# One-hot tiles for the edge-count matmul: both operands built on the scalar engine in one shared ring

A Trainium2 kernel in raw Bass, reviewed for correctness before it was run.

## The reference

~~~python
import numpy as np
import jax
import jax.numpy as jnp
def _softmax(x, axis=-1):
    return jax.nn.softmax(x, axis=axis)
def _gelu(x):
    return jax.nn.gelu(x, approximate=True)
def _silu(x):
    return jax.nn.silu(x)
def _sigmoid(x):
    return jax.nn.sigmoid(x)
def _layernorm(x, axis=-1, eps=1e-05):
    m = jnp.mean(x, axis=axis, keepdims=True)
    v = jnp.var(x, axis=axis, keepdims=True)
    return (x - m) / jnp.sqrt(v + eps)
def _scatter_add(tgt, idx, src, axis=0):
    return tgt.at[idx].add(src)
def _segment_sum(src, seg, n):
    return jax.ops.segment_sum(src, seg, n)
kernel_name = 'mk_gps_d1_gnn_r32_877eb1'
def setup_inputs(seed: int=0):
    np.random.seed(seed)
    _w = jnp.asarray
    def _rec_inputs():
        import jax
        import jax.numpy as jnp
        _gk = jax.random.key(seed)
        x = -0.000364 + 1 * jax.random.normal(jax.random.fold_in(_gk, 1), (625, 768), jnp.float32)
        _s = jax.random.randint(jax.random.fold_in(_gk, 2), (5000,), 0, 625, jnp.int32)
        _d = jax.random.randint(jax.random.fold_in(_gk, 3), (5000,), 0, 625, jnp.int32)
        _loop = jnp.arange(625, dtype=jnp.int32)
        src = jnp.concatenate([_s, _d, _loop])
        dst = jnp.concatenate([_d, _s, _loop])
        _o = jnp.argsort(dst, stable=True)
        src = src[_o]
        dst = dst[_o]
        return (x, src, dst)
    x, src, dst = _rec_inputs()
    def _L0_gnn_setup():
        import jax, jax.numpy as jnp
        import numpy as np
        N, E, DIM, HEADS = (625, 10000, 768, 8)
        HD = DIM // HEADS
        EPS = 1e-05
        def layer_norm(x, w, b):
            mu = jnp.mean(x, axis=-1, keepdims=True)
            var = jnp.var(x, axis=-1, keepdims=True)
            return (x - mu) * jax.lax.rsqrt(var + EPS) * w + b
        def gatv2(x, src, dst, Ws, bs, Wd, bd, attn):
            H, D = attn.shape
            fs = (x @ Ws + bs).reshape(-1, H, D)
            fd = (x @ Wd + bd).reshape(-1, H, D)
            e = jax.nn.leaky_relu(fs[src] + fd[dst], 0.2)
            logits = jnp.einsum('ehd,hd->eh', e, attn)
            m = jax.ops.segment_max(logits, dst, num_segments=N)
            ex = jnp.exp(logits - m[dst])
            denom = jax.ops.segment_sum(ex, dst, num_segments=N)
            alpha = ex / denom[dst]
            out = jax.ops.segment_sum(alpha[:, :, None] * fs[src], dst, num_segments=N)
            return jax.nn.elu(out)
        key = jax.random.key(seed)
        ks = jax.random.split(key, 10)
        s = 1.0 / np.sqrt(DIM)
        return {'x': jax.random.normal(ks[0], (N, DIM), jnp.float32), 'src': jax.random.randint(ks[1], (E,), 0, N, jnp.int32), 'dst': jax.random.randint(ks[2], (E,), 0, N, jnp.int32), 'W1s': jax.random.normal(ks[3], (DIM, DIM), jnp.float32) * s, 'b1s': jnp.zeros((DIM,), jnp.float32), 'W1d': jax.random.normal(ks[4], (DIM, DIM), jnp.float32) * s, 'b1d': jnp.zeros((DIM,), jnp.float32), 'attn1': jax.random.normal(ks[5], (HEADS, HD), jnp.float32) * s, 'ln1_w': jnp.ones((DIM,), jnp.float32), 'ln1_b': jnp.zeros((DIM,), jnp.float32), 'Wos': jax.random.normal(ks[6], (DIM, DIM), jnp.float32) * s, 'bos': jnp.zeros((DIM,), jnp.float32), 'Wod': jax.random.normal(ks[7], (DIM, DIM), jnp.float32) * s, 'bod': jnp.zeros((DIM,), jnp.float32), 'attno': jax.random.normal(ks[8], (1, DIM), jnp.float32) * s, 'lno_w': jnp.ones((DIM,), jnp.float32), 'lno_b': jnp.zeros((DIM,), jnp.float32)}
    _L0_gnn_all = _L0_gnn_setup()
    _L0_gnn_in = {k: v for k, v in _L0_gnn_all.items() if k in ('W1s', 'b1s', 'W1d', 'b1d', 'attn1', 'ln1_w', 'ln1_b', 'Wos', 'bos', 'Wod', 'bod', 'attno', 'lno_w', 'lno_b')}
    del _L0_gnn_all
    def _L0_mix_setup():
        import jax, jax.numpy as jnp
        import numpy as np
        import math
        EPS = 0.001
        def _relu_features(t, proj_mat):
            ratio = 1.0 / math.sqrt(float(proj_mat.shape[0]))
            z = ratio * jnp.einsum('blhd,md->blhm', t, proj_mat)
            return jax.nn.relu(z) + EPS
        key = jax.random.key(seed)
        ks = jax.random.split(key, 6)
        B, L, DIM = (8, 128, 768)
        H, D, M = (12, 64, 256)
        x = jax.random.normal(ks[0], (B, L, DIM), dtype=jnp.float32)
        qkv_w = jax.random.normal(ks[1], (3 * DIM, DIM), dtype=jnp.float32) * DIM ** (-0.5)
        qkv_b = jnp.zeros((3 * DIM,), dtype=jnp.float32)
        proj_w = jax.random.normal(ks[2], (DIM, DIM), dtype=jnp.float32) * DIM ** (-0.5)
        proj_b = jnp.zeros((DIM,), dtype=jnp.float32)
        blocks = []
        for i in range(M // D):
            g = jax.random.normal(ks[3 + 0] if False else jax.random.fold_in(ks[3], i), (D, D), dtype=jnp.float32)
            q, _ = jnp.linalg.qr(g)
            blocks.append(q.T)
        pm = jnp.concatenate(blocks, axis=0)
        mult = jnp.linalg.norm(jax.random.normal(ks[4], (M, D), dtype=jnp.float32), axis=1)
        proj_mat = mult[:, None] * pm
        return {'x': x, 'qkv_w': qkv_w, 'qkv_b': qkv_b, 'proj_w': proj_w, 'proj_b': proj_b, 'proj_mat': proj_mat}
    _L0_mix_all = _L0_mix_setup()
    _L0_mix_in = {k: v for k, v in _L0_mix_all.items() if k in ('qkv_w', 'qkv_b', 'proj_w', 'proj_b', 'proj_mat')}
    del _L0_mix_all
    def _L0_ffn_setup():
        import jax, jax.numpy as jnp
        import numpy as np
        from jax import lax
        DIM = 768
        INTER = 512
        E = 8
        G = 4
        TOPK_G = 2
        TOPK = 2
        ROUTE_SCALE = 1.0
        def _gate(x2, gate_weight, gate_bias):
            T = x2.shape[0]
            scores = jax.nn.sigmoid(x2 @ gate_weight.T)
            s = scores + gate_bias
            sv = s.reshape(T, G, E // G)
            top2, _ = lax.top_k(sv, 2)
            group_scores = top2.sum(-1)
            _, gidx = lax.top_k(group_scores, TOPK_G)
            gmask = jnp.zeros((T, G), bool).at[jnp.arange(T)[:, None], gidx].set(True)
            masked = jnp.where(gmask[:, :, None], sv, -jnp.inf).reshape(T, E)
            _, idx = lax.top_k(masked, TOPK)
            w = jnp.take_along_axis(scores, idx, axis=1)
            w = w / (w.sum(-1, keepdims=True) + 1e-06) * ROUTE_SCALE
            return (w, idx)
        key = jax.random.key(seed)
        ks = jax.random.split(key, 9)
        s = 1.0 / np.sqrt(DIM)
        si = 1.0 / np.sqrt(INTER)
        return {'x': jax.random.normal(ks[0], (4, 128, DIM), jnp.float32), 'gate_weight': jax.random.uniform(ks[1], (E, DIM), jnp.float32, -s, s), 'gate_bias': jnp.zeros((E,), jnp.float32), 'w1': jax.random.uniform(ks[2], (E, INTER, DIM), jnp.float32, -s, s), 'w2': jax.random.uniform(ks[3], (E, DIM, INTER), jnp.float32, -si, si), 'w3': jax.random.uniform(ks[4], (E, INTER, DIM), jnp.float32, -s, s), 'sw1': jax.random.uniform(ks[5], (INTER, DIM), jnp.float32, -s, s), 'sw2': jax.random.uniform(ks[6], (DIM, INTER), jnp.float32, -si, si), 'sw3': jax.random.uniform(ks[7], (INTER, DIM), jnp.float32, -s, s)}
    _L0_ffn_all = _L0_ffn_setup()
    _L0_ffn_in = {k: v for k, v in _L0_ffn_all.items() if k in ('gate_weight', 'gate_bias', 'w1', 'w2', 'w3', 'sw1', 'sw2', 'sw3')}
    del _L0_ffn_all
    return {'x': x, 'src': src, 'dst': dst, 'L0_gnn_W1s': _L0_gnn_in['W1s'], 'L0_gnn_b1s': _L0_gnn_in['b1s'], 'L0_gnn_W1d': _L0_gnn_in['W1d'], 'L0_gnn_b1d': _L0_gnn_in['b1d'], 'L0_gnn_attn1': _L0_gnn_in['attn1'], 'L0_gnn_ln1_w': _L0_gnn_in['ln1_w'], 'L0_gnn_ln1_b': _L0_gnn_in['ln1_b'], 'L0_gnn_Wos': _L0_gnn_in['Wos'], 'L0_gnn_bos': _L0_gnn_in['bos'], 'L0_gnn_Wod': _L0_gnn_in['Wod'], 'L0_gnn_bod': _L0_gnn_in['bod'], 'L0_gnn_attno': _L0_gnn_in['attno'], 'L0_gnn_lno_w': _L0_gnn_in['lno_w'], 'L0_gnn_lno_b': _L0_gnn_in['lno_b'], 'L0_mix_qkv_w': _L0_mix_in['qkv_w'], 'L0_mix_qkv_b': _L0_mix_in['qkv_b'], 'L0_mix_proj_w': _L0_mix_in['proj_w'], 'L0_mix_proj_b': _L0_mix_in['proj_b'], 'L0_mix_proj_mat': _L0_mix_in['proj_mat'], 'L0_ffn_gate_weight': _L0_ffn_in['gate_weight'], 'L0_ffn_gate_bias': _L0_ffn_in['gate_bias'], 'L0_ffn_w1': _L0_ffn_in['w1'], 'L0_ffn_w2': _L0_ffn_in['w2'], 'L0_ffn_w3': _L0_ffn_in['w3'], 'L0_ffn_sw1': _L0_ffn_in['sw1'], 'L0_ffn_sw2': _L0_ffn_in['sw2'], 'L0_ffn_sw3': _L0_ffn_in['sw3']}
def reference(x, src, dst, L0_gnn_W1s, L0_gnn_b1s, L0_gnn_W1d, L0_gnn_b1d, L0_gnn_attn1, L0_gnn_ln1_w, L0_gnn_ln1_b, L0_gnn_Wos, L0_gnn_bos, L0_gnn_Wod, L0_gnn_bod, L0_gnn_attno, L0_gnn_lno_w, L0_gnn_lno_b, L0_mix_qkv_w, L0_mix_qkv_b, L0_mix_proj_w, L0_mix_proj_b, L0_mix_proj_mat, L0_ffn_gate_weight, L0_ffn_gate_bias, L0_ffn_w1, L0_ffn_w2, L0_ffn_w3, L0_ffn_sw1, L0_ffn_sw2, L0_ffn_sw3):
    import jax
    import jax.numpy as jnp
    def _L0_gnn_ref(x, src, dst, W1s, b1s, W1d, b1d, attn1, ln1_w, ln1_b, Wos, bos, Wod, bod, attno, lno_w, lno_b):
        import jax, jax.numpy as jnp
        import numpy as np
        N, E, DIM, HEADS = (625, 10000, 768, 8)
        HD = DIM // HEADS
        EPS = 1e-05
        def layer_norm(x, w, b):
            mu = jnp.mean(x, axis=-1, keepdims=True)
            var = jnp.var(x, axis=-1, keepdims=True)
            return (x - mu) * jax.lax.rsqrt(var + EPS) * w + b
        def gatv2(x, src, dst, Ws, bs, Wd, bd, attn):
            H, D = attn.shape
            fs = (x @ Ws + bs).reshape(-1, H, D)
            fd = (x @ Wd + bd).reshape(-1, H, D)
            e = jax.nn.leaky_relu(fs[src] + fd[dst], 0.2)
            logits = jnp.einsum('ehd,hd->eh', e, attn)
            m = jax.ops.segment_max(logits, dst, num_segments=N)
            ex = jnp.exp(logits - m[dst])
            denom = jax.ops.segment_sum(ex, dst, num_segments=N)
            alpha = ex / denom[dst]
            out = jax.ops.segment_sum(alpha[:, :, None] * fs[src], dst, num_segments=N)
            return jax.nn.elu(out)
        h = gatv2(x, src, dst, W1s, b1s, W1d, b1d, attn1).reshape(N, DIM)
        h = layer_norm(h + x, ln1_w, ln1_b)
        out = gatv2(h, src, dst, Wos, bos, Wod, bod, attno).reshape(N, DIM)
        return layer_norm(out, lno_w, lno_b)
    def _L0_mix_ref(x, qkv_w, qkv_b, proj_w, proj_b, proj_mat):
        import jax, jax.numpy as jnp
        import numpy as np
        import math
        EPS = 0.001
        def _relu_features(t, proj_mat):
            ratio = 1.0 / math.sqrt(float(proj_mat.shape[0]))
            z = ratio * jnp.einsum('blhd,md->blhm', t, proj_mat)
            return jax.nn.relu(z) + EPS
        B, L, DIM = x.shape
        H = 12
        D = DIM // H
        qkv = x @ qkv_w.T + qkv_b
        qkv = qkv.reshape(B, L, 3, H, D)
        q, k, v = (qkv[:, :, 0], qkv[:, :, 1], qkv[:, :, 2])
        q_p = _relu_features(q, proj_mat)
        k_p = _relu_features(k, proj_mat)
        kv = jnp.einsum('blhm,blhd->bhmd', k_p, v)
        k_sum = k_p.sum(axis=1)
        num = jnp.einsum('blhm,bhmd->blhd', q_p, kv)
        den = jnp.einsum('blhm,bhm->blh', q_p, k_sum)
        out = num / den[..., None]
        out = out.reshape(B, L, DIM)
        return out @ proj_w.T + proj_b
    def _L0_ffn_ref(x, gate_weight, gate_bias, w1, w2, w3, sw1, sw2, sw3):
        import jax, jax.numpy as jnp
        import numpy as np
        from jax import lax
        DIM = 768
        INTER = 512
        E = 8
        G = 4
        TOPK_G = 2
        TOPK = 2
        ROUTE_SCALE = 1.0
        def _gate(x2, gate_weight, gate_bias):
            T = x2.shape[0]
            scores = jax.nn.sigmoid(x2 @ gate_weight.T)
            s = scores + gate_bias
            sv = s.reshape(T, G, E // G)
            top2, _ = lax.top_k(sv, 2)
            group_scores = top2.sum(-1)
            _, gidx = lax.top_k(group_scores, TOPK_G)
            gmask = jnp.zeros((T, G), bool).at[jnp.arange(T)[:, None], gidx].set(True)
            masked = jnp.where(gmask[:, :, None], sv, -jnp.inf).reshape(T, E)
            _, idx = lax.top_k(masked, TOPK)
            w = jnp.take_along_axis(scores, idx, axis=1)
            w = w / (w.sum(-1, keepdims=True) + 1e-06) * ROUTE_SCALE
            return (w, idx)
        B, S, D = x.shape
        x2 = x.reshape(-1, D)
        T = x2.shape[0]
        weights, indices = _gate(x2, gate_weight, gate_bias)
        cw = jnp.zeros((T, E), x.dtype).at[jnp.arange(T)[:, None], indices].add(weights)
        h1 = jnp.einsum('td,eid->tei', x2, w1)
        h3 = jnp.einsum('td,eid->tei', x2, w3)
        h = jax.nn.silu(h1) * h3
        y = jnp.einsum('tei,edi,te->td', h, w2, cw)
        z = jax.nn.silu(x2 @ sw1.T) * (x2 @ sw3.T) @ sw2.T
        return (y + z).reshape(B, S, D)
    xn = _layernorm(x, axis=-1)
    x = x + _L0_gnn_ref(xn, src, dst, L0_gnn_W1s, L0_gnn_b1s, L0_gnn_W1d, L0_gnn_b1d, L0_gnn_attn1, L0_gnn_ln1_w, L0_gnn_ln1_b, L0_gnn_Wos, L0_gnn_bos, L0_gnn_Wod, L0_gnn_bod, L0_gnn_attno, L0_gnn_lno_w, L0_gnn_lno_b) + _L0_mix_ref(xn[None], L0_mix_qkv_w, L0_mix_qkv_b, L0_mix_proj_w, L0_mix_proj_b, L0_mix_proj_mat)[0]
    x = x + _L0_ffn_ref(_layernorm(x, axis=-1)[None], L0_ffn_gate_weight, L0_ffn_gate_bias, L0_ffn_w1, L0_ffn_w2, L0_ffn_w3, L0_ffn_sw1, L0_ffn_sw2, L0_ffn_sw3)[0]
    return x
_drawn_inputs = setup_inputs
def setup_inputs(seed=0):
    import zlib
    import numpy as np
    out = dict(_drawn_inputs(seed))
    spreads = {'L0_gnn_b1s': (0.0, 0.1),
     'L0_gnn_b1d': (0.0, 0.8),
     'L0_gnn_ln1_w': (1.0, 0.2),
     'L0_gnn_ln1_b': (0.0, 0.1),
     'L0_gnn_bos': (0.0, 0.1),
     'L0_gnn_bod': (0.0, 0.447),
     'L0_gnn_lno_w': (1.0, 0.2),
     'L0_gnn_lno_b': (0.0, 0.1),
     'L0_mix_qkv_b': (0.0, 0.1),
     'L0_mix_proj_b': (0.0, 0.1),
     'L0_ffn_gate_bias': (0.0, 0.1)}
    factors = {'L0_gnn_W1d': 3.216, 'L0_mix_proj_mat': 8.0}
    for name, (base, spread) in spreads.items():
        noise = np.random.default_rng([zlib.crc32(name.encode()), seed]).standard_normal(out[name].shape)
        drawn = base * np.exp(spread * noise) if base else spread * noise
        out[name] = jnp.asarray(drawn.astype(out[name].dtype))
    for name, factor in factors.items():
        out[name] = (out[name] * factor).astype(out[name].dtype)
    return out
~~~

## The kernel before

This version passed the check below.

Parts that the change does not touch are left out, as marked.

~~~python
from contextlib import ExitStack
import concourse.bass as bass
from concourse import mybir
ACT = mybir.ActivationFunctionType
ALU = mybir.AluOpType
AX = mybir.AxisListType
F32 = mybir.dt.float32
F32R = mybir.dt.float32r
F16 = mybir.dt.float16
I32 = mybir.dt.int32
N = 625
P = 125
T = N // P
D = 768
KC = D // 128
HALF = D // 2
TP = 626
EDGES = 10625
EP = 128
ET = -(-EDGES // EP)
FULL = EDGES // EP
SPREAD = 12
G = 5
W = 6
CELLS = 128 * 3072
NEG_W = 1024
PARTS = ((0, 112), (112, 125))
HEADS1 = 8
DX = D + HEADS1
MH = 12
MD = 64
MF = 256
EXPERTS = 9
ROUTED = EXPERTS - 1
CAP = 128
DE_SLOTS = 8
PROJ_STEPS = 5 + 3 * T
PROJ_FROM = ET - PROJ_STEPS
TREE = N // 2
BL = CAP // 128
JOBS_MIN = -(-2 * N // CAP) // 2 * 2
JOBS = -(-((2 * N + ROUTED * (CAP - 1)) // CAP) // 2) * 2
NB = (JOBS + 2) * BL
INTER = 512
IC = INTER // 128
LN_EPS = 1e-5
NEG = -1.0e30
BIG = 1.0e30
PIECE = 1536
def build(nc, x, src, dst, W1s, b1s, W1d, b1d, attn1, ln1_w, ln1_b, Wos, bos, Wod, bod, attno, lno_w,
          lno_b, qkv_wT, qk_bcols, v_brow, proj_wT, proj_b, proj_matT, gate_wT, gate_bias, moe_w, out):
    ctx = ExitStack()
    with ctx:
        def sem(name):
            return ctx.enter_context(nc.semaphore(name))
        def sb(name, shape, dt, stack=ctx):
            return stack.enter_context(nc.sbuf_tensor(name, shape, dt))
        def zone(tensors):
            with ExitStack() as here:
                return [sb(name, shape, dt, here) for name, shape, dt in tensors]
        def dram(name, shape, dt=F32):
            return nc.dram_tensor(name, shape, dt, kind="Internal").ap()
        WL = [DX, D + 1]
        table_src = [dram(f"table_src{l}", (N, WL[l])) for l in range(2)]
        table_dst = [dram(f"table_dst{l}", (N + 1, WL[l])) for l in range(2)]
        HL = [HEADS1, 1]
        dense_logits = [dram(f"dense_logits{l}", (CELLS, HL[l])) for l in range(2)]
        xf_rows = dram("xf_rows", (N, D))
        y_rows = dram("y_rows", (2 * N + 128, D))
        ident = sb("ident", [128, 128], F32)
        iota_i = sb("iota_i", [128, TP], I32)
        iota_h = sb("iota_h", [128, TP], F16)
        edge_i = sb("edge_i", [ET, 2, EP], I32)
        edge_f = sb("edge_f", [ET, 2, EP], F32)
        src_f = sb("src_f", [EP, ET], F32)
        dst_f = sb("dst_f", [EP, ET], F32)
        dst_bias = sb("dst_bias", [EP, ET], F32)
        src_i = sb("src_i", [EP, ET], I32)
        dst_i = sb("dst_i", [EP, ET], I32)
        cell_i = sb("cell_i", [EP, ET], I32)
        logits = sb("logits", [EP, ET, HEADS1], F32)
        head_sum = sb("head_sum", [EP, 2, HEADS1], F32)
        stats = sb("stats", [P, T, 2, 6], F32)
        mv = sb("mv", [P, T, 2], F32)
        std = sb("std", [P, T], F32)
        rstd = sb("rstd", [P, T], F32)
        eps_ln = sb("eps_ln", [128, 1], F32)
        mxv = sb("mxv", [P, T, HEADS1], F32)
        den = sb("den", [P, T, HEADS1], F32)
        rden = sb("rden", [P, T, HEADS1], F32)
        mix_rden = sb("mix_rden", [P, T, MH], F32)
        qk_bias = sb("qk_bias", [128, 2 * KC], F32)
        cw = sb("cw", [P, T, EXPERTS], F32)
        gate_s = sb("gate_s", [P, T, 8], F32)
        gate_k = sb("gate_k", [P, T, 8], F32)
# ... lines 96 to 127 left out
        scatter_i = sb("scatter_i", [128, BL], I32)
        counts, rows = zone([("counts", [P, T, N], F32), ("rows", [128, 4, D], F32)])
        (hid,) = zone([("hid", [128, 2, IC, TP], F32R)])
        hid_t, hid_rows, raw4, raw5, y_sb = zone([("hid_t", [128, 2, IC, CAP], F32R), ("hid_rows", [128, INTER], F32),
                                                   ("raw4", [128, PIECE], F32), ("raw5", [128, PIECE], F32), ("y_sb", [128, D], F32)])
        sb("zone_d", [128, T * N + 4 * D], F32)
        raw3, xg = zone([("raw3", [128, PIECE], F32), ("xg", [128, D], F32)])
        _, slot_hot, entries = zone([("under_hot", [128, PIECE], F32), ("slot_hot", [P, 2 * T, 128], F32), ("entries", [P, 2 * T, NB, 3], F32)])
        fs = sb("fs", [P, T, DX], F32)
        (wraw8,) = zone([("wraw8", [128, KC, HALF], F32)])
        xt = sb("xt", [128, T * D], F32)
        xt_v = xt[:, 0:KC * N].rearrange("p (k n) -> p k n", k=KC)
        x2 = xt[0:P, :].rearrange("p (t d) -> p t d", t=T)
        (at,) = zone([("at", [128, 2, KC, TP], F32R)])
        mix_qt, mix_kt, mix_v, mix_kp, mix_kv = zone([
            ("mix_qt", [128, 2, N], F32), ("mix_kt", [128, 2, N], F32), ("mix_v", [P, 2, T, 2, MD + 1], F32),
            ("mix_kp", [P, 2, T, MF], F32), ("mix_kv", [128, 2, 2, MD + 1], F32)])
        de, dl_b, dl_a, dl_c, _, dpt1, tree, elu_o_t, elu_m_t = zone([
            ("de", [P, DE_SLOTS, N], F32), ("dl_b", [P, N * 8], F32), ("dl_a", [P, N * 8], F32), ("dl_c", [P, N * 8], F32),
            ("under_raw", [P, 2 * KC * TP + 4 * KC * HALF + 2 * KC * HALF - DE_SLOTS * N - 3 * N * 8], F32), ("dpt", [P, 4 * N], F32),
            ("tree", [P, TREE * 8], F32), ("elu_o", [P, D], F32), ("elu_m", [P, D], F32)])
        dl1 = (dl_a, dl_b, dl_c)
        (atg,) = zone([("atg", [128, 2, KC, CAP], F32R)])
        sb("zone_a", [128, 2 * KC * TP], F32)
        wp0, wp1, wraw0, wraw1, fd_stage = zone([
            ("wp0", [128, 2, KC, HALF], F32R), ("wp1", [128, 2, KC, HALF], F32R),
            ("wraw0", [128, KC, HALF], F32), ("wraw1", [128, KC, HALF], F32), ("fd_stage", [P, T, DX], F32)])
        ring_s, ring_d, hot_s, hot_d = zone([
            ("ring_s", [EP, G, DX], F32), ("ring_d", [EP, G, DX], F32),
            ("hot_s", [EP, G, TP], F16), ("hot_d", [EP, G, TP], F16)])
        _, mix_w, pmt, v_row, mix_out, mix_qp = zone([
            ("under_ring", [P, 2 * G * DX], F32), ("mix_w", [128, 2, KC, 3 * 128], F32),
            ("pmt", [128, MF], F32), ("v_row", [1, D], F32), ("mix_out", [P, T, MH, MD + 1], F32),
            ("mix_qp", [128, 2, 2, N], F32)])
        _, wraw9, wp8, wp9 = zone([
            ("under_ring2", [P, 2 * G * DX], F32), ("wraw9", [128, KC, HALF], F32),
            ("wp8", [128, 2, KC, HALF], F32R), ("wp9", [128, 2, KC, HALF], F32R)])
        wp, wraw = [wp0, wp1] * 4 + [wp8, wp9], [wraw0, wraw1] * 4 + [wraw8, wraw9]
        _, neg = zone([
            ("under_neg", [P, 6 * KC * HALF + T * DX], F32), ("neg", [128, NEG_W], F32)])
        dl2, dpt2, elu_o2, elu_m2 = zone([
            ("dl2", [P, T, N], F32), ("dpt2", [P, 4 * N], F32), ("elu_o2", [P, D], F32), ("elu_m2", [P, D], F32)])
        _, gnn, _, xf = zone([
            ("under_gnn", [P, 2 * G * DX], F32), ("gnn", [P, T, D], F32),
            ("under_xf", [P, 6 * 6 * INTER - 2 * G * DX - 2 * T * D], F32), ("xf", [P, T, D], F32)])
        (we,) = zone([("we", [128, 6, 6 * INTER], F32R)])
        _, eraw, silu = zone([("under_we", [128, 6 * 6 * INTER], F32), ("eraw", [128, 3, PIECE], F32),
                              ("silu", [128, 2, TP], F32)])
        (y_in,) = zone([("y_in", [P, T, 2, D], F32)])
        raws = [eraw[:, 0, :], eraw[:, 1, :], eraw[:, 2, :], raw3[:, :], raw4[:, :], raw5[:, :]]
        sb("zone_c", [128, 6 * 6 * INTER + 3 * PIECE + 2 * TP - T * D], F32)
        b1 = sb("b1", [P, T, D], F32)
        ps = ctx.enter_context(nc.psum_tensor("ps", [128, 8, 512], F32))
# ... lines 181 to 184 left out
        small_loaded = sem("small_loaded")
        rows_loaded = {name: sem("rows_" + name) for name in ("gat1", "ln1", "attn2", "gat2s", "gat2d", "ln2", "proj")}
        ln_var, ln_std, ln_done = sem("ln_var"), sem("ln_std"), sem("ln_done")
        tr_full, tr_hi, tr_lo = sem("tr_full"), sem("tr_hi"), sem("tr_lo")
        raw_loaded = [sem(f"raw_loaded{i}") for i in range(2)]
        w_hi, w_lo = sem("w_hi"), sem("w_lo")
        mm_full, mm_used = sem("mm_full"), sem("mm_used")
        src_written = [sem(f"src_written{l}") for l in range(2)]
        dst_written = [sem(f"dst_written{l}") for l in range(2)]
        pool_turn = sem("pool_turn")
        pool_const = sem("pool_const")
        neg_ready, filled = sem("neg_ready"), [sem(f"filled{l}") for l in range(2)]
        gathered = [sem(f"gathered{j}") for j in range(G)]
        ext_ready, att_scaled = sem("ext_ready"), sem("att_scaled")
        z_ready, mul_ready = [sem(f"z_ready{l}") for l in range(2)], [sem(f"mul_ready{l}") for l in range(2)]
        sum_ready = sem("sum_ready")
        edge_done = [sem(f"edge_done{l}") for l in range(2)]
        scattered = [sem(f"scattered{w}") for w in range(W)]
        hot_square, hot_d_ready = sem("hot_square"), sem("hot_d_ready")
        hot_ready, hot_used, counts_ready = sem("hot_ready"), sem("hot_used"), sem("counts_ready")
        dl_loaded = [[sem(f"dl_loaded{l}_{i}") for i in range((3, T)[l])] for l in range(2)]
        max_ready = [sem(f"max_ready{l}") for l in range(2)]
        exp_ready = [sem(f"exp_ready{l}") for l in range(2)]
        probs_ready = [sem(f"probs_ready{l}") for l in range(2)]
        pt_full = [sem(f"pt_full{l}") for l in range(2)]
        pt_copied = [sem(f"pt_copied{l}") for l in range(2)]
        agg_full = [sem(f"agg_full{l}") for l in range(2)]
        elu_min = [sem(f"elu_min{l}") for l in range(2)]
        elu_max = [sem(f"elu_max{l}") for l in range(2)]
        elu_exp = [sem(f"elu_exp{l}") for l in range(2)]
        out_ready = [sem(f"out_ready{l}") for l in range(2)]
        mixc_loaded = sem("mixc_loaded")
        mixw_loaded = [sem(f"mixw_loaded{i}") for i in range(2)]
        mix_full, mix_used = sem("mix_full"), sem("mix_used")
        mixr_done = sem("mixr_done")
        mixo_done = sem("mixo_done")
        xagain_loaded = sem("xagain_loaded")
# ... lines 222 to 270 left out
        HT_BANK, DOWN_BANKS = 4, (5, 6)
# ... lines 272 to 276 left out
        TABLE = 16 * len(PARTS) * T
# ... lines 278 to 280 left out
        def scatters(l, t):
            return 16 * (l * len(range(t % W, ET, W)) + t // W + 1)
        def gathers(l, t):
            return 32 * (l * len(range(t % G, ET, G)) + t // G + 1)
        weights = [W1s, W1d, Wos, Wod, proj_wT]
        half_of = [(w, h) for w in weights for h in range(2)]
        PT_SLOTS = 4
        AGG_LAG, COPY_LAG, NORM_LAG, ELU_LAG, OUT_LAG = 2, 3, 4, 5, 6
# ... lines 289 to 291 left out
        def _(sp):
# ... lines 293 to 312 left out
            for n, v in enumerate((src, dst)):
                sp.dma_start(edge_i[0:FULL, n, :], v[0:FULL * EP].rearrange("(t p) -> t p", p=EP)).then_inc(idx_loaded, 16)
                sp.dma_start(edge_i[FULL:ET, n, 0:EDGES - FULL * EP],
                             v[FULL * EP:EDGES].rearrange("(t p) -> t p", t=1)).then_inc(idx_loaded, 16)
            load_half(2)
            load_half(3)
# ... lines 319 to 327 left out
            def load_logits(l):
                for t in range(ET - W, ET):
                    sp.wait_ge(scattered[t % W], scatters(l, t))
                sp.wait_ge(edge_done[l], ET)
                if l == 0:
                    sp.wait_ge(hot_used, ET)
                for c in range(T):
                    if l == 1:
# ... lines 336 to 440 left out
        def _(pool):
            pool.memset(ident[:, :], 0.0).then_inc(const_ready, 1)
            pool.wait_ge(const_ready, 1)
            pool.affine_select(out=ident[:, :], in_=ident[:, :], compare_op=ALU.not_equal, fill=1.0, base=0,
                               pattern=[[-1, 128]], channel_multiplier=1).then_inc(const_ready, 1)
            pool.iota(iota_i[:, :], pattern=[[1, TP]], base=0, channel_multiplier=0).then_inc(const_ready, 1)
            pool.memset(eps_ln[:, :], LN_EPS).then_inc(const_ready, 1)
            pool.iota(edge_i[:, 0, :], pattern=[[1, EP]], base=0, channel_multiplier=0)
            pool.iota(edge_i[:, 1, :], pattern=[[0, EP]], base=N, channel_multiplier=0).then_inc(pads_ready, 1)
            pool.memset(neg[:, :], NEG).then_inc(neg_ready, 1)
            pool.memset(ones[:, :], 1.0)
# ... lines 452 to 458 left out
            def edges(l):
                def gather_src(t):
                    j = t % G
                    pool.indirect_dma_start(
                        out=ring_s[:, j, 0:WL[l]], out_offset=None, in_=table_src[l],
                        in_offset=bass.IndirectOffsetOnAxis(ap=src_i[:, t:t + 1], axis=0)).then_inc(gathered[j], 16)
                def gather_dst(t):
                    j = t % G
                    pool.indirect_dma_start(
                        out=ring_d[:, j, 0:WL[l]], out_offset=None, in_=table_dst[l],
                        in_offset=bass.IndirectOffsetOnAxis(ap=dst_i[:, t:t + 1], axis=0)).then_inc(gathered[j], 16)
                def scatter(t):
# ... lines 471 to 482 left out
                pool.wait_ge(filled[l], 16)
                for t in range(ET):
                    pool.wait_ge(edge_done[l], t + 1)
                    if t + G < ET:
                        gather_src(t + G)
                        gather_dst(t + G)
# ... lines 489 to 527 left out
        def _(act):
# ... lines 529 to 533 left out
            def ln_sqrt(n, t):
                act.wait_ge(ln_var, ln_count(n, t))
                act.activation(std[:, t:t + 1], mv[:, t, 1:2], ACT.Sqrt, bias=eps_ln[0:P, :]).then_inc(ln_std, 1)
            def transposed_hi(n, t):
                cols = slice(t * P, (t + 1) * P)
# ... lines 539 to 548 left out
            act.wait_ge(const_ready, 4)
            for t in range(T + 2):
                if t < T:
                    ln_sqrt(0, t)
                if t == T:
                    weights_hi([0])
                if t >= 2:
                    transposed_hi(0, t - 2)
            act.wait_ge(neg_ready, 1)
            act.dma_start(cell_fill[0], neg[:, :].unsqueeze(1).to_broadcast([128, fills[0], NEG_W])).then_inc(filled[0], 16)
            weights_hi([1])
            weights_hi([2, 3])
            act.dma_start(cell_fill[1], neg[:, :].unsqueeze(1).to_broadcast([128, fills[1], NEG_W])).then_inc(filled[1], 16)
            act.wait_ge(idx_ready, 1)
            for t in range(ET):
                j = t % G
                if t >= G:
                    act.wait_ge(hot_used, t - G + 1)
                act.activation(hot_d[:, j, :], iota_h[:, :], ACT.Square, scale=0.25,
                               bias=dst_bias[:, t:t + 1]).then_inc(hot_square, 1)
                act.wait_ge(hot_square, t + 1)
                act.activation(hot_d[:, j, :], hot_d[:, j, :], ACT.Relu, scale=-16.0, bias=1.0).then_inc(hot_d_ready, 1)
            act.wait_ge(hot_used, ET)
            for c in range(T):
                act.copy(counts[:, c, 0:512], ps[0:P, c, :])
                b, o = (5, c * 113) if c < 4 else (6, 0)
                last = act.copy(counts[:, c, 512:N], ps[0:P, b, o:o + 113])
            last.then_inc(counts_ready, 1)
            def dense(l):
                H = HL[l]
                pt = dpt1 if l == 0 else dpt2
                def exps(u):
                    c, h = divmod(u, H)
                    if h == 0:
                        act.wait_ge(max_ready[l], c + 1)
                    if l == 0:
                        if u >= DE_SLOTS:
                            act.wait_ge(pt_full[l], u - DE_SLOTS + 1)
                        o, i = de[:, u % DE_SLOTS, :], dl1[c % 3][:, :].rearrange("p (s h) -> p h s", h=H)[:, h, :]
                    else:
                        o = i = dl2[:, c, :]
                    act.activation(o, i, ACT.Exp, bias=mxv[:, c, h:h + 1]).then_inc(exp_ready[l], 1)
                def copy_probs(v):
                    act.wait_ge(pt_full[l], v + 1)
# ... lines 593 to 596 left out
                if l == 1:
# ... lines 598 to 601 left out
                    for c in range(T + 1):
                        if c < T:
                            act.wait_ge(elu_min[l], c + 1)
                            pv = ps[0:P, 4 + 2 * (c % 2):6 + 2 * (c % 2), 0:HALF]
                            act.activation(elu_o2[:, :].rearrange("p (a d) -> p a d", a=2), pv, ACT.Relu,
                                           scale=rden[:, c, 0:1]).then_inc(elu_max[l], 1)
                            act.activation(elu_m2[:, :], elu_m2[:, :], ACT.Exp).then_inc(elu_exp[l], 1)
                        if c == 0:
# ... lines 610 to 640 left out
            def features(o, src):
                after(act.activation(o, src, ACT.Relu, scale=1.0 / 16))
                return act.activation(o, o, ACT.Copy, bias=1e-3)
            for n, (kind, r, h, i) in enumerate(MIX_STEPS):
                act.wait_ge(mix_full, n + 1)
# ... lines 646 to 649 left out
                if kind in ("q", "k"):
                    which, dstt = (0, mix_qt) if kind == "q" else (1, mix_kt)
                    c0, c1 = MIX_COLS[i]
                    last = act.activation(dstt[:, m, c0:c1], ps[:, b, 0:c1 - c0], ACT.Identity,
                                          bias=qk_bias[:, which * KC + r:which * KC + r + 1])
                elif kind == "v":
                    t0, t1 = (0, 4) if i == 0 else (4, T)
# ... lines 657 to 690 left out
            act.activation(gate_s[:, :, :], ps[0:P, 7, 0:T * 8].rearrange("p (t e) -> p t e", t=T), ACT.Exp,
                           scale=-1.0).then_inc(gate_exp, 1)
            act.wait_ge(xf_stored, 16 * len(PARTS) * T)
            split_hi(None, (4, 5))
            for j in range(IC):
# ... lines 696 to 699 left out
                act.activation(silu[:, j % 2, 0:314], ps[:, a, 0:314], ACT.Silu)
                act.activation(silu[:, j % 2, 314:TP], ps[:, a + 1, 0:312], ACT.Silu).then_inc(silu_done, 1)
                act.wait_ge(hid_f, j + 1)
                act.copy(hid[:, 0, j, :], silu[:, j % 2, :]).then_inc(hid_hi, 1)
# ... lines 704 to 730 left out
        def _(dve):
# ... lines 732 to 744 left out
            def normalise(t, src, dst):
                return dve.tensor_scalar(dst, src, mv[:, t, 0:1], rstd[:, t:t + 1], ALU.subtract, ALU.mult)
            def normalise_rows(t, v):
                after(dve.scalar_tensor_tensor(out=v, in0=v, scalar=mv[:, t, 0:1], in1=rows[0:P, 0, :],
                                               op0=ALU.subtract, op1=ALU.mult))
                return dve.scalar_tensor_tensor(out=v, in0=v, scalar=rstd[:, t:t + 1], in1=rows[0:P, 1, :],
                                                op0=ALU.mult, op1=ALU.add)
            def transposed_lo(n, t):
                cols = slice(t * P, (t + 1) * P)
# ... lines 754 to 760 left out
            def products_out(q, dest, bias_row, name, attention=False, tiles=range(T)):
                h = q % 2
                dve.wait_ge(rows_loaded[name], 48 if name == "gat1" else 16)
                for t in tiles:
# ... lines 765 to 768 left out
                    if attention:
                        dve.wait_ge(mm_used, u + 1)
                        heads = HL[q // 4]
                        DH = D // heads
                        for a in range(heads * h // 2, heads * (h + 1) // 2):
                            part = slice(a * DH, (a + 1) * DH)
                            last = dve.tensor_tensor_reduce(elu_o_t[:, part], dest[:, t, part], rows[0:P, 2, part], 0.2, 0.0,
                                                            ALU.mult, ALU.add, dest[:, t, D + a:D + a + 1])
                        if h == 1:
                            last.then_inc(ext_ready, 1)
# ... lines 779 to 788 left out
                    transposed_lo(0, t - 3)
            weights_lo([1])
            products_out(0, fs, 0, "gat1", attention=True)
            dve.wait_ge(idx_loaded, 64)
            dve.wait_ge(const_ready, 3)
            dve.tensor_copy(edge_f[:, :, :], edge_i[:, :, :]).then_inc(edge_f_ready, 1)
            dve.tensor_copy(iota_h[:, :], iota_i[:, :])
            dve.memset(ones_row[:, :], 1.0)
            dve.memset(cw[:, :, 8:9], 1.0)
            def edge_columns(n):
                return ps[:, 4 + n, 0:ET].rearrange("p (a b) -> p a b", a=SPREAD)
            def in_turn(v):
                return v[:, :].rearrange("p (b a) -> p a b", a=SPREAD)
            dve.wait_ge(edge_tr_full, 1)
            dve.tensor_copy(in_turn(src_f), edge_columns(0))
            dve.tensor_copy(in_turn(dst_f), edge_columns(1))
            dve.tensor_copy(in_turn(src_i), edge_columns(0))
            after(dve.tensor_copy(in_turn(dst_i), edge_columns(1)))
            dve.tensor_scalar(dst_bias[:, :], dst_f[:, :], -0.25, None, ALU.mult)
            dve.scalar_tensor_tensor(out=cell_i[:, :], in0=dst_f[:, :], scalar=float(N), in1=src_f[:, :],
                                     op0=ALU.mult, op1=ALU.add).then_inc(idx_ready, 1)
            dve.wait_ge(dispatch_const, 2)
            dve.tensor_copy(numbers[:, :], iota_i[0:P, 0:128])
            dve.tensor_copy(token_f[:, :, :, :], token_i[:, :, :, :])
            dve.tensor_copy(empty_f[:, :], empty_i[:, :])
            weights_lo([2])
            products_out(1, fs, 0, "gat1", attention=True)
            weights_lo([3])
            products_out(2, fd_stage, 1, "gat1", attention=True)
            products_out(3, fd_stage, 1, "gat1", attention=True)
            def scale_attention(l):
                dve.wait_ge(ext_ready, (2 * l + 2) * T)
                dve.tensor_scalar(rows[:, 2, :], rows[:, 2, :], 0.8, None, ALU.mult).then_inc(att_scaled, 1)
            def edge_sum(l, t):
                j = t % G
                dve.wait_ge(gathered[j], gathers(l, t))
                dve.tensor_tensor(ring_s[:, j, 0:WL[l]], ring_s[:, j, 0:WL[l]], ring_d[:, j, 0:WL[l]], ALU.add).then_inc(z_ready[l], 1)
            def edges_first():
                def hot(t):
                    if t >= G:
                        dve.wait_ge(hot_used, t - G + 1)
                    dve.tensor_scalar(hot_s[:, t % G, :], iota_h[:, :], src_f[:, t:t + 1], None, ALU.is_equal).then_inc(hot_ready, 1)
                def weigh(t):
                    dve.wait_ge(z_ready[0], t + 1)
                    v = ring_s[:, t % G, 0:D]
                    dve.scalar_tensor_tensor(out=v, in0=v, scalar=0.0, in1=rows[:, 2, :], op0=ALU.max, op1=ALU.mult).then_inc(mul_ready[0], 1)
                def heads(t):
                    dve.wait_ge(mul_ready[0], t + 1)
                    dve.tensor_reduce(head_sum[:, t % 2, :], ring_s[:, t % G, 0:D].rearrange("p (h d) -> p h d", h=HEADS1),
                                      AX.X, ALU.add).then_inc(sum_ready, 1)
                def total(t):
                    dve.wait_ge(sum_ready, t + 1)
                    dve.tensor_tensor(logits[:, t, :], head_sum[:, t % 2, :], ring_s[:, t % G, D:DX], ALU.add).then_inc(edge_done[0], 1)
                scale_attention(0)
                hot(0)
                dve.wait_ge(att_scaled, 1)
                for t in range(ET):
                    edge_sum(0, t)
                    if t + 1 < ET:
                        hot(t + 1)
                    weigh(t)
                    if t >= 1:
                        total(t - 1)
                    heads(t)
                total(ET - 1)
            def edges_second():
                def weigh(t):
                    dve.wait_ge(z_ready[1], t + 1)
                    j = t % G
                    dve.scalar_tensor_tensor(out=ring_d[:, j, 0:D], in0=ring_s[:, j, 0:D], scalar=0.0, in1=rows[:, 2, :],
                                             op0=ALU.max, op1=ALU.mult, accum_out=head_sum[:, t % 2, 0:1]).then_inc(mul_ready[1], 1)
                def total(t):
                    dve.wait_ge(mul_ready[1], t + 1)
                    dve.tensor_tensor(logits[:, t, 0:1], head_sum[:, t % 2, 0:1], ring_s[:, t % G, D:D + 1], ALU.add).then_inc(edge_done[1], 1)
                scale_attention(1)
                dve.wait_ge(att_scaled, 2)
                for t in range(ET):
                    edge_sum(1, t)
                    if t >= 1:
                        total(t - 1)
                    weigh(t)
                    if t >= PROJ_FROM:
                        project(t - PROJ_FROM)
                total(ET - 1)
                for i in range(ET - PROJ_FROM, PROJ_STEPS):
                    project(i)
            def divide(t):
                dve.tensor_tensor(b1[:, t, :].rearrange("p (h d) -> p h d", d=MD), mix_out[:, t, :, 0:MD],
                                  mix_rden[:, t, :].unsqueeze(2).to_broadcast([P, MH, MD]), ALU.mult).then_inc(mixo_done, 1)
            def project(i):
                if i == 0:
# ... lines 880 to 897 left out
            def dense(l):
                H = HL[l]
                DH = D // H
# ... lines 901 to 918 left out
                def negate(c):
                    dve.tensor_scalar(mxv[:, c, 0:H], mxv[:, c, 0:H], -1.0, None, ALU.mult).then_inc(max_ready[l], 1)
                def probs(u):
                    c, h = divmod(u, H)
                    dve.wait_ge(exp_ready[l], u + 1)
                    e = de[:, u % DE_SLOTS, :] if l == 0 else dl2[:, c, :]
                    dve.tensor_tensor_reduce(e, e, counts[:, c, :], 1.0, 0.0, ALU.mult, ALU.add,
                                             den[:, c, h:h + 1]).then_inc(probs_ready[l], 1)
                if l == 0:
# ... lines 928 to 938 left out
                for u in range(H * T + OUT_LAG + 2):
# ... lines 940 to 951 left out
                    if rest == 0 and 1 <= c <= T:
# ... lines 953 to 958 left out
                        for b in range(2):
                            last = dve.tensor_tensor(
                                elu_o[:, b * HALF:(b + 1) * HALF].rearrange("p (h d) -> p h d", d=DH),
                                pv[:, b, :].rearrange("p (h d) -> p h d", d=DH),
                                rden[:, c, 4 * b:4 * b + 4].unsqueeze(2).to_broadcast([P, 4, DH]), ALU.mult)
                        after(last)
                        dve.tensor_scalar(elu_m, elu_o, 0.0, None, ALU.min).then_inc(elu_min[l], 1)
# ... lines 966 to 984 left out
            def second():
# ... lines 986 to 990 left out
                for c in range(T + 1):
                    if c < T:
                        dve.wait_ge(agg_full[1], c + 1)
                        pv = ps[0:P, 4 + 2 * (c % 2):6 + 2 * (c % 2), 0:HALF]
                        dve.tensor_scalar(elu_m2[:, :].rearrange("p (a d) -> p a d", a=2), pv, rden[:, c, 0:1], 0.0,
                                          ALU.mult, ALU.min).then_inc(elu_min[1], 1)
                    if c >= 1:
                        o = gnn[:, c - 1, :]
# ... lines 999 to 1086 left out
            def places():
# ... lines 1088 to 1118 left out
                def of_choice(c, width):
                    return choice[:, c, :, :].rearrange("p t j -> p (t j)").unsqueeze(2).to_broadcast([P, 2 * T, width])
                dve.tensor_tensor(slot_hot[:, :, :], numbers[:, :].unsqueeze(1).to_broadcast([P, 2 * T, 128]), of_choice(0, 128), ALU.is_equal)
                after(dve.tensor_tensor(block_hot[:, :, :], numbers[:, 0:NB].unsqueeze(1).to_broadcast([P, 2 * T, NB]), of_choice(1, NB), ALU.is_equal))
                for c in range(3):
                    v = (of_choice(2, NB) if c == 2 else
                         token_f[:, :, :, c].rearrange("p t j -> p (t j)").unsqueeze(2).to_broadcast([P, 2 * T, NB]))
                    last = dve.tensor_tensor(entries[:, :, :, c], block_hot[:, :, :], v, ALU.mult)
                last.then_inc(entries_ready, 1)
            def read_list():
# ... lines 1129 to 1131 left out
                dve.tensor_copy(lst[:, :, 2].bitcast(F32), v[:, :, 2])
                after(dve.tensor_scalar(empty_row[:, :], v[:, :, 1], 0.0, empty_f[:, 0:1], ALU.is_equal, ALU.mult))
                dve.scalar_tensor_tensor(out=lst[:, :, 1], in0=v[:, :, 1], scalar=-1.0, in1=empty_row[:, :],
                                         op0=ALU.add, op1=ALU.add).then_inc(list_ready, 1)
            dve.wait_ge(xf_stored, 16 * len(PARTS) * T)
            split_lo(None, (4, 5))
            for j in range(IC):
                a = 4 * (j % 2) + 2
                dve.wait_ge(silu_done, j + 1)
                dve.tensor_tensor(silu[:, j % 2, 0:314], silu[:, j % 2, 0:314], ps[:, a, 0:314], ALU.mult)
                dve.tensor_tensor(silu[:, j % 2, 314:TP], silu[:, j % 2, 314:TP], ps[:, a + 1, 0:312], ALU.mult).then_inc(hid_f, 1)
                dve.wait_ge(hid_hi, j + 1)
                dve.tensor_tensor(hid[:, 1, j, :], silu[:, j % 2, :], hid[:, 0, j, :].bitcast(F32),
# ... lines 1145 to 1163 left out
            def weighted(g):
# ... lines 1165 to 1167 left out
                for h in range(2):
                    dve.wait_ge(down_full, 2 * g + h + 11)
                    dve.tensor_scalar(y_sb[:, h * HALF:(h + 1) * HALF], ps[:, DOWN_BANKS[h], 0:HALF], w, None, ALU.mult).then_inc(down_used, 1)
            def start():
                tokens_lo(0)
            def body(g):
# ... lines 1174 to 1177 left out
                if not first(g):
                    dve.wait_ge(ht_full, g)
                dve.tensor_tensor(hid_rows[:, :], silu[:, 0, 0:INTER], ps[:, 1, :], ALU.mult).then_inc(hid_f, 1)
                tokens_lo(g + 1)
                split_lo(g + 1, (2, 3))
# ... lines 1183 to 1196 left out
        def _(pe):
# ... lines 1198 to 1232 left out
            pe.wait_ge(const_ready, 2)
            for t in range(T):
                transposes(0, t, b1)
            pe.wait_ge(tr_lo, 4)
            products(0, 0)
            pe.wait_ge(edge_f_ready, 1)
            pe.wait_ge(tr_lo, T)
            for n in range(2):
                last = pe.transpose(ps[:, 4 + n, 0:ET], edge_f[:, n, :], ident[0:ET, 0:ET])
            last.then_inc(edge_tr_full, 1)
            for q in range(1, 4):
                products(q, 0)
            pe.wait_ge(mm_used, 20)
            pe.wait_ge(idx_ready, 1)
            cbanks = [(c, 0, 0, 512) for c in range(T)] + [(5 if c < 4 else 6, c * 113 if c < 4 else 0, 512, N) for c in range(T)]
            def count(j, start):
                for n, (b, o, s0, s1) in enumerate(cbanks):
                    c = n % T
                    last = pe.matmul(ps[0:P, b, o:o + s1 - s0], hot_d[:, j, c * P:(c + 1) * P], hot_s[:, j, s0:s1],
                                     start=start and (n <= 5 or n == 9), stop=False, skip_group_check=True)
                last.then_inc(hot_used, 1)
            for t in range(ET):
                pe.wait_ge(hot_ready, t + 1)
                pe.wait_ge(hot_d_ready, t + 1)
                count(t % G, t == 0)
            def dense(l):
                H = HL[l]
                DH = D // H
                pt = dpt1 if l == 0 else dpt2
                for u in range(H * T + AGG_LAG):
                    if u < H * T:
                        c, h = divmod(u, H)
                        pe.wait_ge(probs_ready[l], u + 1)
                        if u >= 2:
                            pe.wait_ge(pt_copied[l], u - 1)
                        e = de[:, u % DE_SLOTS, :] if l == 0 else dl2[:, c, :]
                        for s in range(T):
                            last = pe.transpose(pt_psum(u)[:, s * P:(s + 1) * P], e[:, s * P:(s + 1) * P], ident[0:P, 0:P])
                        last.then_inc(pt_full[l], 1)
                    v = u - AGG_LAG
                    if v >= 0:
                        c, h = divmod(v, H)
# ... lines 1275 to 1374 left out
            for j in range(IC):
# ... lines 1376 to 1379 left out
                for m in range(2):
                    for n, (a, b_) in enumerate(((0, 314), (314, TP))):
                        bank = 4 * (j % 2) + 2 * m + n
                        if j == 2 and bank == 3:
# ... lines 1384 to 1470 left out
MIX_STEPS = mixer_steps()
MIX_COLS = ((0, 313), (313, N))
# ... lines 1473 to 1481 left out
_ORDER = ['x', 'src', 'dst', 'W1s', 'b1s', 'W1d', 'b1d', 'attn1', 'ln1_w', 'ln1_b', 'Wos', 'bos', 'Wod', 'bod',
# ... lines 1483 to 1507 left out
def kernel(**inputs):
# ... lines 1509 to 1515 left out
    for name in _ORDER:
        v = laid[name]
        arrays[f"in_{name}_dram"] = v
        args[name] = nc.dram_tensor(f"in_{name}_dram", v.shape, _mybir.dt.from_np(v.dtype), kind="ExternalInput").ap()
    args['out'] = nc.dram_tensor("out_0_dram", (N, D), _mybir.dt.from_np(_np.dtype('float32')), kind="ExternalOutput").ap()
# ... lines 1521 to 1524 left out
~~~

## The change

The edge-count matmul needs two one-hot matrices per edge tile, one for sources and one for destinations. The change takes the source comparison off the busy vector engine and builds both on the scalar engine, as `Square` of a quarter of the index difference followed by `Relu(1 - 16·s)`. The two operands sit side by side in one tile `hot[EP, G, 2, TP]`, so one `Relu` covers both and one semaphore, `hot_ready`, tells the tensor engine that the slot is full. `hot_bias` holds the two negated, scaled index columns.

~~~diff
--- before.py
+++ after.py
@@ -73,9 +73,9 @@
         edge_i = sb("edge_i", [ET, 2, EP], I32)
         edge_f = sb("edge_f", [ET, 2, EP], F32)
         src_f = sb("src_f", [EP, ET], F32)
         dst_f = sb("dst_f", [EP, ET], F32)
-        dst_bias = sb("dst_bias", [EP, ET], F32)
+        hot_bias = sb("hot_bias", [EP, 2, ET], F32)
         src_i = sb("src_i", [EP, ET], I32)
         dst_i = sb("dst_i", [EP, ET], I32)
         cell_i = sb("cell_i", [EP, ET], I32)
         logits = sb("logits", [EP, ET, HEADS1], F32)
@@ -151,11 +151,10 @@
         sb("zone_a", [128, 2 * KC * TP], F32)
         wp0, wp1, wraw0, wraw1, fd_stage = zone([
             ("wp0", [128, 2, KC, HALF], F32R), ("wp1", [128, 2, KC, HALF], F32R),
             ("wraw0", [128, KC, HALF], F32), ("wraw1", [128, KC, HALF], F32), ("fd_stage", [P, T, DX], F32)])
-        ring_s, ring_d, hot_s, hot_d = zone([
-            ("ring_s", [EP, G, DX], F32), ("ring_d", [EP, G, DX], F32),
-            ("hot_s", [EP, G, TP], F16), ("hot_d", [EP, G, TP], F16)])
+        ring_s, ring_d, hot = zone([
+            ("ring_s", [EP, G, DX], F32), ("ring_d", [EP, G, DX], F32), ("hot", [EP, G, 2, TP], F16)])
         _, mix_w, pmt, v_row, mix_out, mix_qp = zone([
             ("under_ring", [P, 2 * G * DX], F32), ("mix_w", [128, 2, KC, 3 * 128], F32),
             ("pmt", [128, MF], F32), ("v_row", [1, D], F32), ("mix_out", [P, T, MH, MD + 1], F32),
             ("mix_qp", [128, 2, 2, N], F32)])
@@ -199,9 +198,9 @@
         z_ready, mul_ready = [sem(f"z_ready{l}") for l in range(2)], [sem(f"mul_ready{l}") for l in range(2)]
         sum_ready = sem("sum_ready")
         edge_done = [sem(f"edge_done{l}") for l in range(2)]
         scattered = [sem(f"scattered{w}") for w in range(W)]
-        hot_square, hot_d_ready = sem("hot_square"), sem("hot_d_ready")
+        hot_square = sem("hot_square")
         hot_ready, hot_used, counts_ready = sem("hot_ready"), sem("hot_used"), sem("counts_ready")
         dl_loaded = [[sem(f"dl_loaded{l}_{i}") for i in range((3, T)[l])] for l in range(2)]
         max_ready = [sem(f"max_ready{l}") for l in range(2)]
         exp_ready = [sem(f"exp_ready{l}") for l in range(2)]
@@ -563,12 +562,13 @@
             for t in range(ET):
                 j = t % G
                 if t >= G:
                     act.wait_ge(hot_used, t - G + 1)
-                act.activation(hot_d[:, j, :], iota_h[:, :], ACT.Square, scale=0.25,
-                               bias=dst_bias[:, t:t + 1]).then_inc(hot_square, 1)
-                act.wait_ge(hot_square, t + 1)
-                act.activation(hot_d[:, j, :], hot_d[:, j, :], ACT.Relu, scale=-16.0, bias=1.0).then_inc(hot_d_ready, 1)
+                for n in range(2):
+                    act.activation(hot[:, j, n, :], iota_h[:, :], ACT.Square, scale=0.25,
+                                   bias=hot_bias[:, n, t:t + 1]).then_inc(hot_square, 1)
+                act.wait_ge(hot_square, 2 * t + 2)
+                act.activation(hot[:, j, :, :], hot[:, j, :, :], ACT.Relu, scale=-16.0, bias=1.0).then_inc(hot_ready, 1)
             act.wait_ge(hot_used, ET)
             for c in range(T):
                 act.copy(counts[:, c, 0:512], ps[0:P, c, :])
                 b, o = (5, c * 113) if c < 4 else (6, 0)
@@ -803,9 +803,10 @@
             dve.tensor_copy(in_turn(src_f), edge_columns(0))
             dve.tensor_copy(in_turn(dst_f), edge_columns(1))
             dve.tensor_copy(in_turn(src_i), edge_columns(0))
             after(dve.tensor_copy(in_turn(dst_i), edge_columns(1)))
-            dve.tensor_scalar(dst_bias[:, :], dst_f[:, :], -0.25, None, ALU.mult)
+            dve.tensor_scalar(hot_bias[:, 0, :], src_f[:, :], -0.25, None, ALU.mult)
+            dve.tensor_scalar(hot_bias[:, 1, :], dst_f[:, :], -0.25, None, ALU.mult)
             dve.scalar_tensor_tensor(out=cell_i[:, :], in0=dst_f[:, :], scalar=float(N), in1=src_f[:, :],
                                      op0=ALU.mult, op1=ALU.add).then_inc(idx_ready, 1)
             dve.wait_ge(dispatch_const, 2)
             dve.tensor_copy(numbers[:, :], iota_i[0:P, 0:128])
@@ -823,12 +824,8 @@
                 j = t % G
                 dve.wait_ge(gathered[j], gathers(l, t))
                 dve.tensor_tensor(ring_s[:, j, 0:WL[l]], ring_s[:, j, 0:WL[l]], ring_d[:, j, 0:WL[l]], ALU.add).then_inc(z_ready[l], 1)
             def edges_first():
-                def hot(t):
-                    if t >= G:
-                        dve.wait_ge(hot_used, t - G + 1)
-                    dve.tensor_scalar(hot_s[:, t % G, :], iota_h[:, :], src_f[:, t:t + 1], None, ALU.is_equal).then_inc(hot_ready, 1)
                 def weigh(t):
                     dve.wait_ge(z_ready[0], t + 1)
                     v = ring_s[:, t % G, 0:D]
                     dve.scalar_tensor_tensor(out=v, in0=v, scalar=0.0, in1=rows[:, 2, :], op0=ALU.max, op1=ALU.mult).then_inc(mul_ready[0], 1)
@@ -839,14 +836,11 @@
                 def total(t):
                     dve.wait_ge(sum_ready, t + 1)
                     dve.tensor_tensor(logits[:, t, :], head_sum[:, t % 2, :], ring_s[:, t % G, D:DX], ALU.add).then_inc(edge_done[0], 1)
                 scale_attention(0)
-                hot(0)
                 dve.wait_ge(att_scaled, 1)
                 for t in range(ET):
                     edge_sum(0, t)
-                    if t + 1 < ET:
-                        hot(t + 1)
                     weigh(t)
                     if t >= 1:
                         total(t - 1)
                     heads(t)
@@ -1247,14 +1241,13 @@
             cbanks = [(c, 0, 0, 512) for c in range(T)] + [(5 if c < 4 else 6, c * 113 if c < 4 else 0, 512, N) for c in range(T)]
             def count(j, start):
                 for n, (b, o, s0, s1) in enumerate(cbanks):
                     c = n % T
-                    last = pe.matmul(ps[0:P, b, o:o + s1 - s0], hot_d[:, j, c * P:(c + 1) * P], hot_s[:, j, s0:s1],
+                    last = pe.matmul(ps[0:P, b, o:o + s1 - s0], hot[:, j, 1, c * P:(c + 1) * P], hot[:, j, 0, s0:s1],
                                      start=start and (n <= 5 or n == 9), stop=False, skip_group_check=True)
                 last.then_inc(hot_used, 1)
             for t in range(ET):
                 pe.wait_ge(hot_ready, t + 1)
-                pe.wait_ge(hot_d_ready, t + 1)
                 count(t % G, t == 0)
             def dense(l):
                 H = HL[l]
                 DH = D // H
~~~

## The check

The check is the build for the chip, then a run in the instruction-level simulator with its race detector on. The run must end, and the outputs must be finite and agree with the reference within bounds. The ways it can end:

A. it passes
B. a data race: two accesses to the same memory (SBUF, PSUM or DRAM) that nothing orders, a PSUM bank conflict among them
C. a semaphore race: a wait that different increments can meet, or an increment or clear that is not ordered with a wait and can change what the wait sees
D. deadlock or hang: instructions wait on each other for ever, whether the build finds the cycle, the simulator stops, or the run times out
E. NaN or inf turns up in an output or on the way
F. wrong values: finite, but they differ from the reference by more than the check allows
G. a read of memory that was never written or still holds another tile's data, or an access out of bounds
H. the build refuses the kernel: no space, an operand or instruction that the hardware rules do not allow, or a check of the builder such as low-precision accumulation
I. the chip stops the program with an error

## The review, before the run

**Where `hot` lies, and who else is there.** This is the place that deserves the least trust. `zone` frees its tensors on exit, so consecutive zones start at the same address. The `under_ring` and `under_neg` fillers are sized on that assumption. The weight zone and the ring zone therefore both start right after `zone_a`. Bytes per partition from that point:

- `wp0` 0–18432 and `wp1` 18432–36864. Within `wp1`, hi is 18432–27648 and lo is 27648–36864, taking index 1 as the low part, as in `hid[:, 1, j, :]`.
- `wraw0` 36864–46080, `wraw1` 46080–55296, then `fd_stage`.
- `ring_s` 0–15520, `ring_d` 15520–31040.
- Old `hot_s` 31040–37300, old `hot_d` 37312–43572.
- New `hot` 31040–43560, with 2504 bytes per slot: slot 0 is 31040–33544, slot 1 is 33544–36048, slot 2 is 36048–38552.

In the old layout everything the scalar engine wrote (`hot_d`) fell inside `wraw0`. The part over `wp1` was `hot_s`. The vector engine wrote it only after `products_out(3, fd_stage, 1, ...)`, when the products using `wp1` had finished.

Now the scalar engine writes slots 0, 1 and part of 2 over the low half of `wp1`.

**What orders those writes.** The scalar engine runs `weights_hi([2, 3])`, starts the `cell_fill[1]` DMA, does `act.wait_ge(idx_ready, 1)`, and enters the loop. For t < 5 the `hot_used` wait is skipped.

`idx_ready` is incremented by the `cell_i` instruction. On the vector engine that comes before `weights_lo([2])`, `products_out(1)`, `weights_lo([3])`, `products_out(2)` and `products_out(3)`. Half 3 uses `wp1` (`[wp0, wp1] * 4`). Its low part is written by `weights_lo([3])`, which needs the high part from `weights_hi`. The tensor engine then reads it in `products(3, 0)`.

Both that chain and the first `Square` into `hot[:, 0, 0, :]` follow `weights_hi` of half 3, and nothing orders one against the other. The first bytes written, 31040–32292 on all 128 partitions, lie inside `wp1` lo. The conflicts are write against write with the vector engine and write against read with the tensor engine. The Trainium skill, "Trainium Architecture — The Big Picture", says that engines synchronise only through semaphores, and no semaphore covers this pair. `pe.wait_ge(mm_used, 20)` guards the PSUM banks on the tensor engine and does not hold the scalar engine back.

**`wraw0` under slots 2–4.** The scalar engine already wrote here as `hot_d` in the version that passed, at the same program point. Nothing new.

**Semaphore counts.** `hot_square` rises by 2 per trip and the wait is `2 * t + 2`. `hot_ready` rises once per trip and is waited for at `t + 1`. `hot_used` rises once per `count`, and the slot-reuse wait is `t - G + 1`. All match over 84 trips. Dropping `hot_d_ready` is consistent because the single `Relu` covers both halves.

**`hot_bias`.** Both columns are written after `after(...)` on the vector engine and before the `idx_ready` instruction, as `dst_bias` was. `iota_h` is written earlier on the same engine.

**Later reuse.** `load_logits(0)` still waits for `hot_used` at ET before `dl_c` can replace the hot region.

**Numerics.** Equal indices give 1, a difference of 1 gives 1 − 16/16 = 0, and larger differences clamp to 0. The largest square, about (625/4)² = 24414, fits fp16. The padding sources 1 to 127 and destination 625 stay in range.

**Shapes and PSUM.** The operand slices are [128, 125] and at most [128, 512], as before. The start flags and banks are unchanged.

**SBUF space.** `hot` has the size of the two old tiles. `hot_bias` adds 336 bytes. The visible zones sum to about 183 KB and the visible small tensors to about 13 KB, against about 208 KiB usable. A refusal for space is unlikely, though some allocations are not shown.

**Deadlock.** In the loop the only other engine the scalar engine waits on is the tensor engine, through `hot_used`. The vector engine has lost waits and gained none. No cycle appears.

Chances: A 6%, B 87%, C 1%, D 1%, E 1%, F 2%, G 1%, H 1%, I 0%.

Forecast: B.

## The result

The version read memory that it had not written, or went out of bounds.

~~~text
RuntimeError: Attempt to read data for sbuf tensor hot (id: 106) accessed memory that's potentially conflicting with
  - wp1 (line 57, 
~~~

## The repair

A later version passed the same check. Against the failing version:

~~~diff
--- before.py
+++ after.py
@@ -553,18 +553,19 @@
                     weights_hi([0])
                 if t >= 2:
                     transposed_hi(0, t - 2)
             act.wait_ge(neg_ready, 1)
             act.dma_start(cell_fill[0], neg[:, :].unsqueeze(1).to_broadcast([128, fills[0], NEG_W])).then_inc(filled[0], 16)
             weights_hi([1])
             weights_hi([2, 3])
             act.dma_start(cell_fill[1], neg[:, :].unsqueeze(1).to_broadcast([128, fills[1], NEG_W])).then_inc(filled[1], 16)
             act.wait_ge(idx_ready, 1)
+            act.wait_ge(mm_full, 20)
             for t in range(ET):
                 j = t % G
                 if t >= G:
                     act.wait_ge(hot_used, t - G + 1)
                 for n in range(2):
                     act.activation(hot[:, j, n, :], iota_h[:, :], ACT.Square, scale=0.25,
                                    bias=hot_bias[:, n, t:t + 1]).then_inc(hot_square, 1)
                 act.wait_ge(hot_square, 2 * t + 2)
                 act.activation(hot[:, j, :, :], hot[:, j, :, :], ACT.Relu, scale=-16.0, bias=1.0).then_inc(hot_ready, 1)
~~~

## Why

**The fault.** The new ring `("hot", [EP, G, 2, TP], F16)` shares memory with `wp1`, because both zones start after `zone_a`. Counted in bytes per partition from there, `wp1` covers 18432–36864 and its second half covers 27648–36864. `hot` covers 31040–43560 in slots of 2504 bytes. Slots 0 and 1 and the first 816 bytes of slot 2 therefore lie in the second half of `wp1`.

Of the two one-hot tiles, the scalar engine in the passing version wrote only `hot_d`, at 37312–43572, clear of `wp1`. The part over `wp1` was `hot_s`. The vector engine wrote that in `edges_first`, later in its own program than `weights_lo([3])` and `products_out(3, ...)`.

**Order of events.** Before the loop the scalar engine's last wait is `act.wait_ge(idx_ready, 1)`. The vector engine raises `idx_ready` with the `cell_i` instruction, ahead of `weights_lo([2])`, `products_out(1, ...)` and `weights_lo([3])`. Half 3 uses `wp1`.

Trips t = 0 to 4 skip the `hot_used` wait, so the scalar engine could fill all five slots before `weights_lo([3])` wrote the low part of `wp1` over slots 0 to 2. Each slot is written in full by `Square` before anything reads it. A read of `hot` can therefore meet bytes of `wp1` only if `wp1` was written in between. The message says this: a read for `hot` conflicts with `wp1`.

**Which write and which read.** `weights_lo([1])`, also into `wp1`, precedes `idx_ready` on the vector engine. `weights_hi` precedes the loop on the scalar engine. Of the writes that the printed code shows, that leaves `weights_lo([3])`. Its body is left out, so its use of index 1 is inferred, though the message fits it.

Two reads are possible: `Relu` over a slot, or the matmul in `count`. The first `count` comes after `products(3, 0)` and `pe.wait_ge(mm_used, 20)`. By then `weights_lo([3])` has certainly run, so any of its writes that landed on a filled slot would be seen there at the latest. The message does not say which read was caught.

**The repair.** The added line is `act.wait_ge(mm_full, 20)`. Four products of T = 5 tiles make 20, the same number the tensor engine already waits for on `mm_used`. The lines that increment `mm_full` are left out. Read this way, 20 means that `products(3, 0)` has finished reading `wp1`, and therefore that `weights_lo([3])` had already written it.

So one wait orders the write against `hot`, and also the opposite hazard, `hot` overwriting weights that the tensor engine has still to read. It is a true ordering and does not merely silence the check. It closes no cycle: the weights those products need from the scalar engine are finished above it in that engine's code.

The printed repair has no other change. The `hot_bias` columns, the merged `hot_ready`, the counts and the layout stayed, and the later version passed.

The evidence does not settle which trip failed, or whether the race detector would also have reported the pair had the run gone on.

## On a chip

Yes, it can do harm: the skill's overview page says that engines synchronise only through semaphores and that unsynchronised access to the same memory is a real hazard. By the code, unless the scalar engine happened to reach its loop only after the fourth product had read its weights, either weight bytes would be read as fp16 one-hots and spoil the edge counts, or one-hots would be read as weights in the fourth product. Not run on a chip.

## The review in hindsight

The review found the cause: `hot` slots 0 to 2 over the low half of `wp1`, `idx_ready` raised too early, and nothing ordering `weights_lo([3])` against the first `Square`. The deciding step was laying both zones out in bytes and comparing which engine wrote the overlapping part before and after the change.

It chose the wrong letter, B at 87% with G at 1%. Its list of conflicts stopped at "write against write with the vector engine and write against read with the tensor engine". It did not follow the write pair on to the readers of `hot`, the `Relu` and the matmul in `count`. Once `wp1` is written over a filled slot, the next of those reads meets another tensor's bytes.

The code shows that this follows whenever such an overwrite happens; whether it happens depends on timing. Slots 0 to 4 are not read by the tensor engine until after `pe.wait_ge(mm_used, 20)`, well after `weights_lo([3])`. The simulator refuses such a read, so G deserved a large share. Which check fires first was not to be had from the code alone.

## What to carry to other kernels

When tensors share memory through overlapping zones, moving a write to another engine or changing a ring's layout can change which old tenant lies under which slot and whether anything still orders the two. Compute the byte ranges and find a semaphore that proves the last write and last read of the old tenant are done. A wait for the new writer's inputs, such as `idx_ready`, is by itself no such proof, and the first lap of a ring has no slot-reuse wait to cover for it. When forecasting the symptom, follow the overlap to the next read: an unordered overwrite can first appear as a read of another tensor's bytes and not as a reported race.
